# A change to a kernel

A Trainium2 kernel in raw Bass. Each change is traced through the code before it is run; then its result is given, and at the end why.

## The inputs

From the reference program:

~~~python
kernel_name = 'mk_decoder_preln_d1_seqx_r4_64c6d7'
~~~

The reference program's inputs, by name, type and shape:

~~~text
x: float32 [4, 512, 512]
itok_BxS_13_99985: int32 [4, 512]
ctx_2048: float32 [4, 512, 512]
L0_attn_Wq: float32 [512, 512]
L0_attn_bq: float32 [512]
L0_attn_Wk: float32 [512, 512]
L0_attn_bk: float32 [512]
L0_attn_Wv: float32 [512, 512]
L0_attn_bv: float32 [512]
L0_attn_Wo: float32 [512, 512]
L0_attn_bo: float32 [512]
L0_ffn_w_gate: float32 [2048, 512]
L0_ffn_w_up: float32 [2048, 512]
L0_ffn_w_down: float32 [512, 2048]
L0_ffn_ln_weight: float32 [2048]
~~~

## The kernel

This version passes the check below. Parts that the changes do not touch are left out, as marked.

~~~python
from contextlib import ExitStack
import numpy as np
import concourse.bass as bass
from concourse import mybir
F32, F32R, BF16, F16, I32 = mybir.dt.float32, mybir.dt.float32r, mybir.dt.bfloat16, mybir.dt.float16, mybir.dt.int32
ALU, ACT, AX = mybir.AluOpType, mybir.ActivationFunctionType, mybir.AxisListType
P = 128
BATCH, SEQ, D = 4, 512, 512
TOK = BATCH * SEQ
HEADS, HD = 16, 32
GH = P // HD
HG = HEADS // GH
# ... lines 13 to 22 stand in the diff
EXPERTS, VOCAB = 4, 25000
IDS_PER_EXPERT = VOCAB // EXPERTS
IDS = TOK // P
ROUTED_TILES = TOK // P + EXPERTS - 1
# ... lines 27 to 29 left out
ROUTE_COUNTED, ROUTE_STEPS = 10, 32
# ... lines 31 to 36 left out
CHK = F // FC
TILES = TOK // P
WCHUNKS = 4
CHUNK = D * F // P // WCHUNKS
# ... lines 41 to 45 left out
XQ_STEPS, HQ_STEPS = 3, 5
def attention_phase(nc, io, x1, slot_tokens, sh):
    xin = io["x"]
    with ExitStack() as ctx:
        def sb(name, shape, dt=F32):
            return ctx.enter_context(nc.sbuf_tensor(name, shape, dt))
        def ps(name, shape, dt=F32):
            return ctx.enter_context(nc.psum_tensor(name, shape, dt))
        def sem(name):
            return ctx.enter_context(nc.semaphore(name))
        ident, rows, expert_of = sh["ident"], sh["rows"], sh["expert_of"]
# ... lines 57 to 61 left out
        bq_sb, bk_sb = sb("bq_sb", [P, HG]), sb("bk_sb", [P, HG])
        bv_sb, bo_sb = sb("bv_sb", [P, D]), sb("bo_sb", [P, D])
        ident_bf = sb("ident_bf", [P, P], BF16)
        window_mask = sb("window_mask", [P, P], BF16)
        minus_half = sb("minus_half", [P, TT])
        one_col = sb("one_col", [P, 1])
        bn_st = sb("bn_st", [P, TT, 6])
        bn_mv = sb("bn_mv", [P, TT, 2])
# ... lines 70 to 77 stand in the diff
        norm = sb("norm", [P, SEQ])
        probs = sb("probs", [P, 2 * GH * SEQ + GH * BAND])
        sinks = sb("sinks", [P, GH, SINKS])
        sinks_T = sb("sinks_T", [GH * SINKS, 2, P])
        v_sinks = sb("v_sinks", [GH * SINKS, HG, GH * HD])
        aT_hi, aT_lo = sb("aT_hi", [P, HG, SEQ], F32R), sb("aT_lo", [P, HG, SEQ], F32R)
# ... lines 84 to 88 left out
        above = sb("above", [P, EXPERTS + 1, IDS])
        chosen = sb("chosen", [P, EXPERTS, IDS])
        in_row = sb("in_row", [P, EXPERTS, IDS])
        row_total = sb("row_total", [P, EXPERTS])
        before, ones = norm[:, 0:P], norm[:, P:2 * P]
# ... lines 94 to 102 left out
        slot = sb("slot", [P, IDS], I32)
# ... lines 104 to 110 left out
        reached = sb("reached", [P, EXPERTS - 1, ROUTED_TILES])
        expert_f = sb("expert_f", [P, ROUTED_TILES])
        s_ps = ps("s_ps", [P, GH, SEQ])
        pT_ps = ps("pT_ps", [P, 2, GH * P])
        pv_ps = ps("pv_ps", [P, SEQ])
        side_ps = ps("side_ps", [P, SEQ])
        w_loaded = {n: sem(f"w{n}_loaded") for n in "qkvo"}
        bias_loaded, wide_bias_loaded, biases_ready = sem("bias_loaded"), sem("wide_bias_loaded"), sem("biases_ready")
        consts_ready, w_hi_ready, w_lo_ready = sem("consts_ready"), sem("w_hi_ready"), sem("w_lo_ready")
# ... lines 120 to 126 stand in the diff
        sinks_gathered = sem("sinks_gathered")
        v_sinks_cleared, v_sinks_loaded = sem("v_sinks_cleared"), sem("v_sinks_loaded")
        v_moved, c_split, rows_clipped = sem("v_moved"), sem("c_split"), sem("rows_clipped")
        c_loaded = [sem(f"c_loaded{n}") for n in range(EXPERTS)]
        piece_loaded, piece_done = sem("piece_loaded"), sem("piece_done")
        ids_loaded, route, counted, route_consts = sem("ids_loaded"), sem("route"), sem("counted"), sem("route_consts")
        list_cleared, list_written, list_loaded = sem("list_cleared"), sem("list_written"), sem("list_loaded")
        scores_ready, max_ready, exp_done = sem("scores_ready"), sem("max_ready"), sem("exp_done")
# ... lines 135 to 141 left out
        def slots_of(qt):
            sink, kts, _ = blocks(qt)
            return kts[:2] + (["sink"] if sink else []) + kts[2:] + (["rinv"] if qt == TT - 1 else [])
        def width(qt):
            sink, kts, _ = blocks(qt)
            return SINKS * sink + P * len(kts)
        SLOTS = 4
# ... lines 149 to 156 stand in the diff
            return b * (GU * SLOTS) + (g * TT + qt) * SLOTS + k
        def copies_before(b, g, qt, k):
# ... lines 159 to 165 stand in the diff
        TURNED = {(1, 3): "X0", (2, 0): "X1", (2, 1): "X2", (2, 2): "X3"}
        def taken(b, name):
            return name not in LATE if b == 0 else name in LAST if b == BATCH - 1 else True
        def round_of(b, kinds):
            names = AHEAD if b < 0 else [n for n in IN_ROUND if taken(b, n)]
            return [n for n in names if n[0] in kinds]
        def nth(b, name, kinds="XQKVO"):
            return sum(len(round_of(r, kinds)) for r in range(-1, b)) + round_of(b, kinds).index(name) + 1
        def nth_in(b, g, name, kinds="XQKVO"):
            return nth(b if g else -1, name, kinds)
        def heads_of(g, name):
            return int(name[1]) + (HG if g >= 2 else 0)
        def projected(b, g, qt):
            name = PROJECTED[g].split()[qt]
            return None if name == "-" or (g and not taken(b, name)) else name
        def turned(b, g, qt):
# ... lines 182 to 188 stand in the diff
        stage = {"q": weights[0], "k": weights[1], "v": v_next, "o": xres}
        with nc.Block() as block:
            @block.sync
            def _(sp):
                for t in range(TT):
                    sp.dma_start(xn[:, t, :], xin[t * P:t * P + P, :]).then_inc(first_loaded[t], 16)
                for n in "qkvo":
                    sp.dma_start(stage[n][:], io[f"w{n}"].rearrange("(k p) n -> p k n", p=P)).then_inc(w_loaded[n], 16)
                    if n == "q":
                        sp.dma_start(tid[:], io["tid"].rearrange("(p t) one -> p (t one)", p=P)).then_inc(ids_loaded, 16)
                        sp.dma_start(bq_sb[:], io["bq"]).then_inc(bias_loaded, 16)
# ... lines 200 to 215 stand in the diff
                        sp.dma_start(v_sinks[SINKS * h:SINKS * h + SINKS, :, HD * h:HD * h + HD], heads[:, :, h, :])\
                            .then_inc(v_sinks_loaded, 16)
                def load_piece(b, n):
                    if b or n:
                        sp.wait_ge(piece_done, b * PIECES + n)
                    cols = slice(n % 2 * CHUNK // 2, n % 2 * CHUNK // 2 + CHUNK // 2)
                    sp.dma_start(w_piece[:], io["w_ffn"][bass.ds(b * WCHUNKS + n // 2, 1), :, cols].rearrange("one p n -> p (one n)"))\
                        .then_inc(piece_loaded, 16)
                def load_expert(n):
                    sp.dma_start((xn, v_next)[n % 2][:], io["c"][SPLIT_ORDER[n]].rearrange("(k p) n -> p k n", p=P))\
                        .then_inc(c_loaded[n], 16)
                def load_x(b):
                    sp.dma_start(xn[:], xin[b * SEQ:b * SEQ + SEQ, :].rearrange("(t p) d -> p t d", p=P)).then_inc(x_loaded, 16)
# ... lines 229 to 265 stand in the diff
                sp.dma_start(rows[:], slot_tokens.rearrange("(p s) one -> p (s one)", p=P)).then_inc(list_loaded, 16)
                batch(BATCH - 1, True)
                for t in range(TT):
                    sp.wait_ge(x1_ready, t + 1)
                    sp.dma_start(x1[(BATCH - 1) * SEQ + t * P:(BATCH - 1) * SEQ + t * P + P, :], xres[:, t, :]).then_inc(last_stored, 16)
                sp.wait_ge(last_stored, TT * 16)
                sp.wait_ge(list_loaded, 16)
            @block.gpsimd
            def _(pool):
                nc.gpsimd.memset(ident[:], 0.0).then_inc(consts_ready, 1)
                nc.gpsimd.memset(ident_bf[:], 0.0).then_inc(consts_ready, 1)
                nc.gpsimd.memset(window_mask[:], 0.0).then_inc(consts_ready, 1)
# ... lines 278 to 286 left out
                nc.gpsimd.memset(ones, 1.0).then_inc(route_consts, 1)
                nc.gpsimd.memset(before, 1.0).then_inc(route_consts, 1)
# ... lines 289 to 305 left out
                def split(b, g):
                    pool.wait_ge(attn_ready, b * HG + g + 1)
                    if g == HG:
                        pool.wait_ge(side_left, nth(b + 1, "O3"))
                    nc.gpsimd.tensor_tensor(aT_hi[:, g % HG, :], norm[:], one_col[:].to_broadcast([P, SEQ]), ALU.mult)\
                        .then_inc(attn_hi_ready, 1)
                    pool.wait_ge(attn_hi_ready, b * HG + g + 1)
                    nc.gpsimd.tensor_tensor(aT_lo[:, g % HG, :], norm[:], aT_hi[:, g % HG, :].bitcast(F32), ALU.subtract)\
                        .then_inc(attn_split, 1)
                rstds(0)
                pool.wait_ge(list_cleared, 16)
                pool.wait_ge(route, ROUTE_STEPS)
# ... lines 318 to 330 left out
                def expert_hi(n):
                    e = SPLIT_ORDER[n]
                    pool.wait_ge(c_loaded[n], 16)
                    if e != PLACE["v"]:
                        pool.wait_ge(side_done, nth(BATCH - 1, "K3"))
                    nc.gpsimd.tensor_tensor(place(sh["w_hi"], e), (xn, v_next)[n % 2][:],
                                            one_col[:].unsqueeze(2).to_broadcast([P, DK, D]), ALU.mult).then_inc(c_split, 1)
                def expert_lo(n):
                    e = SPLIT_ORDER[n]
                    pool.wait_ge(c_split, 2 * n + 1)
                    nc.gpsimd.tensor_tensor(place(sh["w_lo"], e), (xn, v_next)[n % 2][:], place(sh["w_hi"], e).bitcast(F32),
                                            ALU.subtract).then_inc(c_split, 1)
                def add_bo(b):
                    pool.wait_ge(wide_bias_loaded, 32)
# ... lines 345 to 376 left out
                split(b, 2)
# ... lines 378 to 380 left out
                split(b, 3)
            @block.scalar
            def _(act):
                nc.scalar.preload_act_table(ACT.Exp)
                def weight_hi(i, n):
                    act.wait_ge(w_loaded[n], 16)
                    nc.scalar.activation(w_hi[n][:], stage[n][:], ACT.Identity, scale=SCALE if n == "q" else 1.0)\
                        .then_inc(w_hi_ready, 1)
                def x_hi(r, t, bank):
# ... lines 390 to 411 stand in the diff
                    for h in (2 * s, 2 * s + 1):
                        nc.scalar.activation(weights[qt][:, h, at:at + width(qt)], s_ps[:, h, 0:width(qt)], ACT.Exp,
                                             bias=neg_max[:, qt % 2, h:h + 1],
                                             accum_out=sums[:, g % 2, qt, h:h + 1]).then_inc(exp_done, 1)
                def copy_slot(b, g, qt, k):
                    act.wait_ge(slot_transposed, slots_before(b, g, qt, k) + 1)
                    slot = slots_of(qt)[k]
                    if slot == "sink":
                        out, turned_p = sinks_T[:, QUERY_PLACE[qt] % 2, :], pT_ps[0:GH * SINKS, 0, 0:P]
                    else:
                        a, z = columns(qt, slot)
                        out, turned_p = weights[qt][:, :, a:z], pT_ps[:, 0, :].rearrange("p (h n) -> p h n", h=GH)
                    nc.scalar.activation(out, turned_p, ACT.Identity).then_inc(slot_copied[0], 1)
                def unit(b, g, qt, last):
                    nxt = (g, qt + 1) if qt + 1 < TT else (g + 1, 0)
                    more = not (last and nxt == (HG, 0))
                    copy_slot(b, g, qt, 0)
                    if more:
                        exps(b, *nxt, 0)
                        exps(b, *nxt, 1)
# ... lines 432 to 438 stand in the diff
                    if g and not last and qt % 2:
                        n = 2 * (g - 1) + qt // 2
                        act.wait_ge(piece_loaded, b * (16 * PIECES) + 16 * n + 16)
                        nc.scalar.activation(w_piece[:], w_piece[:], ACT.Abs,
# ... lines 443 to 450 stand in the diff
                    for g in range(1, HG if last else HG + 1):
                        for qt in range(TT):
                            unit(b, g, qt, last)
# ... lines 454 to 457 left out
            def _(dve):
# ... lines 459 to 464 left out
                def variance_of(b, t):
                    nc.vector.bn_aggr(bn_mv[:, t, :], bn_st[:, t, :]).then_inc(stats_done, 1)
                    dve.wait_ge(stats_done, b * TT + t + 1)
                    nc.vector.tensor_scalar(var_eps[:, t:t + 1], bn_mv[:, t, 1:2], LN_EPS, None, ALU.add).then_inc(eps_added, 1)
                def normalize(b, t):
                    dve.wait_ge(rstd_ready, b + 1)
                    nc.vector.tensor_scalar(xn[:, t, :], xn[:, t, :], bn_mv[:, t, 0:1], rstd[:, t:t + 1],
                                            ALU.subtract, ALU.mult).then_inc(xn_ready, 1)
                def weight_lo(i, n):
                    dve.wait_ge(w_hi_ready, i + 1)
                    nc.vector.scalar_tensor_tensor(w_lo[n][:], stage[n][:], SCALE if n == "q" else 1.0,
                                                   w_hi[n][:].bitcast(F32), ALU.mult, ALU.subtract).then_inc(w_lo_ready, 1)
                def x_lo(r, t, bank):
                    dve.wait_ge(side_hi, nth(r, f"X{t}", "XQK"))
# ... lines 479 to 489 stand in the diff
                def x1_of(b, t, bank, done):
                    dve.wait_ge(bo_added, b * TT + TT)
                    nc.vector.tensor_tensor(xres[:, t, :], bank, xres[:, t, :], ALU.add).then_inc(done, 1)
                done = [0]
                def then(instruction):
                    done[0] += 1
                    instruction.then_inc(route, 1)
                    dve.wait_ge(route, done[0])
# ... lines 498 to 509 left out
                nc.vector.tensor_scalar(bq_sb[:], bq_sb[:], SCALE, None, ALU.mult).then_inc(biases_ready, 1)
                dve.wait_ge(biases_ready, 1)
                weight_lo(2, "v")
                qk_lo(0, "Q", nth(-1, "Q0", "XQK"))
                qk_lo(0, "K", nth(-1, "K0", "XQK"), pT_ps[:, 0, :])
# ... lines 515 to 520 left out
                then(nc.vector.memset(above[:, EXPERTS, :], 0.0))
                for e in range(1, EXPERTS):
                    then(nc.vector.tensor_scalar(above[:, e, :], tid_f[:], float(e * IDS_PER_EXPERT), None, ALU.is_ge))
                then(nc.vector.tensor_tensor(chosen[:], above[:, 0:EXPERTS, :], above[:, 1:EXPERTS + 1, :], ALU.subtract))
                then(nc.vector.tensor_reduce(row_total[:], chosen[:], AX.X, ALU.add))
# ... lines 526 to 536 stand in the diff
                                            AX.X, ALU.max, negate=True).then_inc(max_ready, 1)
                def invert(b, g):
                    dve.wait_ge(exp_done, units_before(b, g + 1, 0) * GH)
                    if g:
                        dve.wait_ge(rinv_widened, b * HG + g)
                    nc.vector.reciprocal(rinv[:], sums[:, g % 2]).then_inc(rinv_ready, 1)
                def attn_of(b, g):
                    dve.wait_ge(slot_copied[1], copies_before(b, g, TT - 1, SLOTS - 1) + 1)
                    dve.wait_ge(heads_done, b * HG + g + 1)
                    nc.vector.tensor_tensor(norm[:], pv_ps[:], norm[:], ALU.mult).then_inc(attn_ready, 1)
                def copy_slot(b, g, qt, k):
                    slot = slots_of(qt)[k]
                    dve.wait_ge(slot_transposed, slots_before(b, g, qt, k) + 1)
                    if slot == "rinv":
                        nc.vector.tensor_copy(norm[:], pT_ps[:, 1, :]).then_inc(slot_copied[1], 1)
# ... lines 552 to 555 left out
                def unit(b, g, qt, last):
                    nxt = (g, qt + 1) if qt + 1 < TT else (g + 1, 0)
# ... lines 558 to 575 left out
                    if qt >= 2:
                        a, z = columns(qt, "sink")
                        dve.wait_ge(exp_done, units_before(b, g, qt) * GH + GH)
# ... lines 579 to 587 left out
                    if name and name[0] == "O":
                        dve.wait_ge(side_done, nth(b, name))
# ... lines 590 to 599 left out
                    if last and (g, qt) in BO_UNITS:
# ... lines 601 to 603 left out
                        nc.vector.tensor_tensor(xres[:, t, :], xres[:, t, :], bo_sb[:], ALU.add).then_inc(bo_added, 1)
                    if last and (g, qt) == (HG - 1, 2):
                        e = SPLIT_ORDER[-1]
                        dve.wait_ge(c_split, 2 * EXPERTS - 1)
                        nc.vector.tensor_tensor(place(sh["w_lo"], e), v_next[:], place(sh["w_hi"], e).bitcast(F32), ALU.subtract)\
                            .then_inc(c_split, 1)
                    if (g, qt) == (HG, 0):
                        dve.wait_ge(side_left, nth(b, "V3"))
                        nc.vector.tensor_copy(v_sb[:], v_next[:]).then_inc(v_moved, 1)
# ... lines 613 to 616 left out
                then(nc.vector.tensor_reduce(tiles_of[:], tile_full[:], AX.X, ALU.add))
                then(nc.vector.memset(first_tile[:], 0.0))
                then(nc.vector.tensor_tensor_scan(first_tile[:, 1:EXPERTS + 1], ones[:, 0:EXPERTS], tiles_of[:], 0.0,
                                                  ALU.mult, ALU.add))
                then(nc.vector.scalar_tensor_tensor(base[:], first_tile[:, 0:EXPERTS], float(P), counts[:, 0, :], ALU.mult, ALU.add))
                then(nc.vector.tensor_tensor(rank[:], in_row[:], base[:].unsqueeze(2).to_broadcast([P, EXPERTS, IDS]), ALU.add))
                then(nc.vector.scalar_tensor_tensor(rank[:], rank[:], -1.0, chosen[:], ALU.add, ALU.mult))
                then(nc.vector.tensor_reduce(slot_f[:], rank[:].rearrange("p e t -> p t e"), AX.X, ALU.add))
                then(nc.vector.tensor_copy(slot[:], slot_f[:]))
                then(nc.vector.tensor_scalar(slot_tile[:], slot[:], P.bit_length() - 1, None, ALU.arith_shift_right))
                then(nc.vector.tensor_scalar(slot_row[:], slot[:], P - 1, None, ALU.bitwise_and))
                then(nc.vector.scalar_tensor_tensor(slot_at[:], slot_row[:], float(ROUTED_TILES), slot_tile[:], ALU.mult, ALU.add))
                for e in range(1, EXPERTS):
                    then(nc.vector.tensor_scalar(reached[:, e - 1, :], tile_no_f[:], first_tile[:, e:e + 1], None, ALU.is_ge))
# ... lines 631 to 638 stand in the diff
                    for g in range(1, HG if last else HG + 1):
                        for qt in range(TT):
                            unit(b, g, qt, last)
                for b in range(BATCH - 1):
# ... lines 643 to 646 left out
                nc.vector.tensor_scalar(sh["rows_from"][:], rows[:], float(TOK - 1), None, ALU.min).then_inc(rows_clipped, 1)
                attn_of(b, HG - 1)
                for t in range(TT):
                    dve.wait_ge(o_projected, t + 1)
                    x1_of(b, t, s_ps[:, t, :], x1_ready)
            @block.tensor
            def _(pe):
# ... lines 654 to 662 left out
                def project(name, out, blocks_):
                    i = int(name[1])
                    rows, cols = slice(i * P, i * P + P), slice(i * P, i * P + P)
                    if name[0] == "O":
                        rows = place_of(i)
                    steps = []
                    for k in blocks_:
                        if name[0] in "QK":
                            n = name[0].lower()
                            steps.append(((w_hi[n][:, k, cols], w_lo[n][:, k, cols]), (xT_hi[:, k, :], xT_lo[:, k, :])))
                        elif name[0] == "V":
                            steps.append(((xT_hi[:, k, rows], xT_lo[:, k, rows]), (w_hi["v"][:, k, :], w_lo["v"][:, k, :])))
                        else:
                            steps.append(((aT_hi[:, k, rows], aT_lo[:, k, rows]), (w_hi["o"][:, k, :], w_lo["o"][:, k, :])))
                    return product(out, steps, blocks_[0] == 0, blocks_[-1] == DK - 1)
                def side(b, number, name):
                    pe.wait_ge(side_left, number - 1)
                    if name[0] == "X":
                        pe.wait_ge(xn_ready, (b + 1) * TT + int(name[1]) + 1)
                        transpose_x(int(name[1]), side_ps).then_inc(side_done, 1)
                    elif name == "O0":
                        pe.wait_ge(attn_split, (b + 1) * HG - 1)
                        project(name, side_ps[:], whole[:-1])
                        pe.wait_ge(attn_split, (b + 1) * HG)
# ... lines 687 to 713 stand in the diff
                        pe.wait_ge(slot_copied[k % 2], copies_before(b, g, qt, k))
                    if k == 0:
                        pe.wait_ge(exp_done, units_before(b, g, qt) * GH + GH)
                    if slot == "rinv":
                        pe.wait_ge(rinv_widened, b * HG + g + 1)
                        for t in range(TT):
                            last = nc.tensor.transpose(pT_ps[:, 1, place_of(t)], norm[:, t * P:t * P + P], ident[:])
                    elif slot == "sink":
                        pe.wait_ge(sinks_gathered, 2 * (b * HG + g) + qt - 1)
                        last = nc.tensor.transpose(pT_ps[0:GH * SINKS, 0, 0:P], sinks[:].rearrange("p h n -> p (h n)"), ident[:])
                    else:
                        a, z = columns(qt, slot)
                        for h in range(GH):
                            last = nc.tensor.transpose(pT_ps[:, k % 2, h * P:h * P + P], weights[qt][:, h, a:z], ident[:])
# ... lines 728 to 731 left out
                def attend(b, g, pair, slot, first, final):
# ... lines 733 to 735 left out
                    if slot == "sink":
                        pe.wait_ge(v_sinks_loaded, 16 * GH * (b + 1 + (g == HG)))
# ... lines 738 to 742 left out
                    for h in range(GH):
                        f = (g % HG * GH + h) * HD
                        p = PAIR[pair][:, :, h, a:z] if both else weights[pair][:, h, a:z]
                        last = nc.tensor.matmul(pv_ps[HD * h:HD * h + HD, to], v_sb[:, slot, f:f + HD], p,
                                                start=first, stop=final, tile_position=(0, HD * h))
                    return last
                def attend_pair(b, g, pair):
# ... lines 750 to 753 left out
                    slots = [2, 1, 3, "sink"] if pair else slots_of(pair)
                    for n, slot in enumerate(slots):
                        last = attend(b, g, pair, slot, n == 0, n + 1 == len(slots))
                    if pair:
                        last.then_inc(heads_done, 1)
# ... lines 759 to 766 stand in the diff
                    if name:
                        side(b, nth_in(b, g, name), name)
                    transpose_slot(b, g, qt, 2)
                    transpose_slot(b, g, qt, 3)
# ... lines 771 to 773 left out
                    if name:
                        side(b, nth(b, name), name)
                pe.wait_ge(consts_ready, 8)
                for t in range(TT):
                    pe.wait_ge(xn_ready, t + 1)
                    transpose_x(t, s_ps[:, t, :]).then_inc(side_done, 1)
                pe.wait_ge(side_left, nth(-1, "X3"))
                whole = list(range(DK))
                pe.wait_ge(w_lo_ready, 1)
# ... lines 783 to 804 stand in the diff
                    for g in range(1, HG if last else HG + 1):
                        for qt in range(TT):
                            unit(b, g, qt, last)
# ... lines 808 to 810 left out
                pe.wait_ge(exp_done, BATCH * GU * GH)
                pe.wait_ge(attn_split, BATCH * HG - 1)
                for t in range(TT):
                    project(f"O{t}", s_ps[:, t, :], whole[:-1])
                pe.wait_ge(attn_split, BATCH * HG)
                for t in range(TT):
                    project(f"O{t}", s_ps[:, t, :], whole[-1:]).then_inc(o_projected, 1)
def expert_phase(nc, io, x1, x2, sh):
    with ExitStack() as ctx:
        def sb(name, shape, dt=F32):
            return ctx.enter_context(nc.sbuf_tensor(name, shape, dt))
        def ps(name, shape, dt=F32):
            return ctx.enter_context(nc.psum_tensor(name, shape, dt))
        def sem(name):
            return ctx.enter_context(nc.semaphore(name))
        ident, rows, expert_of = sh["ident"], sh["rows"], sh["expert_of"]
# ... lines 827 to 867 left out
        assert sum(chunk_of(s) is not None for s in range(ROUTED_TILES)) == CHUNKS
        def one(s):
            return bass.ds(s, 1)
        with nc.Block() as block:
            @block.sync
            def _(sp):
                sp.wait_ge(gathered[1], 16)
                for n in range(CHUNKS):
                    if n >= STAGES:
                        sp.wait_ge(w_clipped, n - STAGES + 1)
                    sp.dma_start(w_stage[:, stage_of(n), :], io["w_ffn"][n]).then_inc(w_loaded[stage_of(n)], 16)
# ... lines 879 to 914 left out
            def _(act):
                nc.scalar.preload_act_table(ACT.Silu)
                def xT_hi_of(s):
                    act.wait_ge(xn_transposed, s + 1)
                    nc.scalar.activation(xT_hi[:], xT_ps[:], ACT.Identity).then_inc(xT_hi_ready, 1)
# ... lines 920 to 928 left out
                for s in range(ROUTED_TILES):
# ... lines 930 to 938 left out
                    nc.scalar.activation(aT_hi[:], aT_ps[:], ACT.Identity).then_inc(aT_hi_ready, 1)
            @block.vector
            def _(dve):
# ... lines 942 to 945 left out
                def variance_of(s):
# ... lines 947 to 949 left out
                    nc.vector.tensor_scalar(var_eps[:, h:h + 1], bn_mv[:, h, 1:2], LN_EPS, None, ALU.add).then_inc(eps_added, 1)
                def normalize(s):
                    h = s % 2
                    dve.wait_ge(rstd_ready, s + 1)
                    nc.vector.tensor_scalar(xn[:, h, :], xg[s], bn_mv[:, h, 0:1], rstd[:, h:h + 1],
                                            ALU.subtract, ALU.mult).then_inc(xn_ready, 1)
                def xT_lo_of(s):
                    dve.wait_ge(xT_hi_ready, s + 1)
                    nc.vector.tensor_tensor(xT_lo[:], xT_ps[:], xT_hi[:].bitcast(F32), ALU.subtract).then_inc(xT_lo_ready, 1)
                def x2_of(s):
                    dve.wait_ge(y_ready, s + 1)
                    nc.vector.tensor_tensor(xg[s], y_ps[:], xg[s], ALU.add).then_inc(x2_ready, 1)
                def clip(n):
                    tern = w_tern[:, n, :]
                    dve.wait_ge(w_shifted, n + 1)
                    nc.vector.tensor_scalar(tern, w_stage[:, stage_of(n), :], -ROUND, 1.0, ALU.add, ALU.min).then_inc(w_clipped, 1)
                    dve.wait_ge(w_clipped, n + 1)
                    nc.vector.tensor_scalar(tern, tern, -1.0, None, ALU.max).then_inc(w_ready, 1)
                nc.vector.tensor_reduce(abs_row[:], abs_sum[:].rearrange("p n w -> p w n"), AX.X, ALU.add).then_inc(row_summed, 1)
# ... lines 969 to 980 left out
                for s in range(ROUTED_TILES):
# ... lines 982 to 993 left out
                    nc.vector.tensor_tensor(aT_lo[:], aT_ps[:], aT_hi[:].bitcast(F32), ALU.subtract).then_inc(aT_lo_ready, 1)
# ... lines 995 to 1001 left out
            def _(pe):
# ... lines 1003 to 1009 left out
                def expert_product(out, hi, lo, first):
                    n = 0
                    for k in range(DK):
                        at = bass.ds(first + k, 1)
# ... lines 1014 to 1042 left out
def ffn_phase(nc, io, x2, y, sh):
    with ExitStack() as ctx:
        def sb(name, shape, dt=F32):
            return ctx.enter_context(nc.sbuf_tensor(name, shape, dt))
        def ps(name, shape, dt=F32):
            return ctx.enter_context(nc.psum_tensor(name, shape, dt))
        def sem(name):
            return ctx.enter_context(nc.semaphore(name))
# ... lines 1051 to 1099 left out
        HALF = F // HALVES
# ... lines 1101 to 1105 left out
        with nc.Block() as block:
            @block.sync
            def _(sp):
                for t in range(2):
                    sp.dma_start(xt[t], x2[t * P:t * P + P, :]).then_inc(x_loaded[t], 16)
                sp.dma_start(ln_w[:], io["ln_w"].to_broadcast([P, F])).then_inc(lnw_loaded, 16)
                for t in range(2, len(homes)):
                    sp.dma_start(xt[t], x2[t * P:t * P + P, :]).then_inc(x_loaded[t], 16)
                for t in range(TILES):
                    m = t % len(homes)
                    sp.wait_ge(x_loaded[m], t // len(homes) * 16 + 16)
                    sp.wait_ge(y_ready, t + 1)
                    sp.dma_start(y[t * P:t * P + P, :], xt[t]).then_inc(y_stored[m], 16)
                    if inside(t + len(homes)):
                        sp.wait_ge(y_stored[m], t // len(homes) * 16 + 16)
                        sp.dma_start(xt[t + len(homes)], x2[(t + len(homes)) * P:(t + len(homes)) * P + P, :]).then_inc(x_loaded[m], 16)
                for m in range(len(homes)):
                    sp.wait_ge(y_stored[m], 16 * len(range(m, TILES, len(homes))))
# ... lines 1124 to 1163 left out
            def _(act):
# ... lines 1165 to 1173 left out
                def xqT_of(t):
                    act.wait_ge(xq_transposed, t + 1)
                    nc.scalar.activation(xqT[:, t % 2], xT_ps[:], ACT.Identity, bias=minus_offset[:]).then_inc(xqT_ready, 1)
# ... lines 1177 to 1197 left out
                for t in range(TILES):
                    before = inside(t - 1)
# ... lines 1200 to 1221 left out
            def _(dve):
# ... lines 1223 to 1226 left out
                def variance_of(t):
# ... lines 1228 to 1231 left out
                    nc.vector.tensor_scalar(var_eps[:, i:i + 1], bn_mv[:, i, 1:2], LN_EPS, None, ALU.add).then_inc(eps_added, 1)
# ... lines 1233 to 1240 left out
                def scale_x(t):
                    at = t * XQ_STEPS
                    dve.wait_ge(xq_step, at + 1)
# ... lines 1244 to 1246 left out
                    dve.wait_ge(xq_step, at + 2)
                    nc.vector.reciprocal(x_inv[:], x_max127[:]).then_inc(xq_step, 1)
                def quantize_x(t):
# ... lines 1250 to 1252 left out
                    nc.vector.tensor_scalar(xq_big[:], xn[:], x_inv[:], CODE, ALU.mult, ALU.add).then_inc(xq_ready, 1)
# ... lines 1254 to 1264 left out
                def sum_squares(t):
                    dve.wait_ge(sq_ready, (t + 1) * HALVES)
                    nc.vector.tensor_reduce(h_ss[:], h_sq[:, t % 2, :], AX.X, ALU.add).then_inc(ss_ready, 1)
                    dve.wait_ge(ss_ready, t + 1)
                    nc.vector.tensor_scalar(h_var[:], h_ss[:], 1.0 / F, RMS_EPS, ALU.mult, ALU.add).then_inc(h_var_ready, 1)
                def scale_h(t):
                    i = t % 2
                    at = t * HQ_STEPS
                    dve.wait_ge(hw_max_ready, (t + 1) * HALVES)
                    nc.vector.tensor_reduce(h_top[:], hw_max[:, i, :], AX.X, ALU.max).then_inc(hq_step, 1)
                    dve.wait_ge(hq_step, at + 1)
                    dve.wait_ge(rms_ready, t + 1)
                    nc.vector.tensor_scalar(h_max[:], h_top[:], h_rms[:], Q_EPS, ALU.mult, ALU.max).then_inc(hq_step, 1)
                    dve.wait_ge(hq_step, at + 2)
# ... lines 1279 to 1281 left out
                    dve.wait_ge(hq_step, at + 4)
                    nc.vector.tensor_scalar(h_mul[:], h_inv[:], h_rms[:], QMAX, ALU.mult, ALU.mult).then_inc(hq_step, 1)
                def quantize_h(t):
                    i = t % 2
                    dve.wait_ge(hq_step, (t + 1) * HQ_STEPS)
                    for n in range(HALVES):
                        cols = slice(n * HALF, n * HALF + HALF)
# ... lines 1289 to 1292 left out
                def y_of(t):
                    dve.wait_ge(y_summed, t + 1)
                    nc.vector.scalar_tensor_tensor(xt[t], y_ps[:], y_scale[:, t % 2:t % 2 + 1], xt[t],
                                                   ALU.mult, ALU.add).then_inc(y_ready, 1)
# ... lines 1297 to 1342 left out
            def _(pe):
# ... lines 1344 to 1349 left out
                def gate_up(t, c):
                    cols = slice(c * CHK, c * CHK + CHK)
# ... lines 1352 to 1379 left out
                for t in range(TILES):
                    before = inside(t - 1)
# ... lines 1382 to 1451 left out
~~~

## The check

Each version is built for the chip and then run in the instruction-level simulator with its race detector on. The run must end, and the outputs must be finite and agree with the reference within bounds. A version can fail by a data race, a semaphore race, a deadlock, NaN or inf, wrong values, a read of memory that it has not written, or a refusal by the build. The simulator fills memory that was never written with NaN and refuses most reads of bytes that still belong to an earlier tile.

## Change 1, to the kernel above

~~~diff
--- before.py
+++ after.py
@@ -13,10 +13,10 @@
 DK = D // P
 TT = SEQ // P
 UNITS = HG * TT
-KST = 3 * HD
 SINKS = 4
 SCALE = HD ** -0.5
 BAND = SINKS + 3 * P
+KEYS = 2 * (SINKS + 2 * P)
 QUERY_PLACE = (0, 1, 3, 2)
 BANNED = -1e30
 LN_EPS = 1e-5
@@ -70,8 +70,8 @@
         var_eps, rstd = sb("var_eps", [P, TT]), sb("rstd", [P, TT])
         xT_hi, xT_lo = w_hi["x"], w_lo["x"]
         v_sb = sb("v_sb", [P, TT, D])
-        qk_parts = sb("qk_parts", [P, 4, SEQ], F32R)
-        qk_stack = [sb(f"qk_stack{i}", [KST, GH, 2, SEQ], F32R) for i in range(2)]
+        q_hi, q_lo = sb("q_hi", [P, HG, SEQ], F32R), sb("q_lo", [P, HG, SEQ], F32R)
+        k_hi, k_lo = sb("k_hi", [P, HG, KEYS], F32R), sb("k_lo", [P, HG, KEYS], F32R)
         neg_max = sb("neg_max", [P, 2, GH])
         sums = sb("sums", [P, 2, TT, GH])
         rinv = sb("rinv", [P, TT, GH])
@@ -120,7 +120,6 @@
         first_loaded = [sem(f"first_loaded{t}") for t in range(TT)]
         x_loaded, xres_loaded = sem("x_loaded"), sem("xres_loaded")
         x1_stored, last_stored = sem("x1_stored"), sem("last_stored")
-        stacked = [sem("stacked0"), sem("stacked1")]
         stats_step, stats_done, eps_added = sem("stats_step"), sem("stats_done"), sem("eps_added")
         rstd_ready, xn_ready = sem("rstd_ready"), sem("xn_ready")
         side_done, side_hi, side_left = sem("side_done"), sem("side_hi"), sem("side_left")
@@ -149,8 +148,10 @@
         assert all(len(slots_of(qt)) == SLOTS for qt in range(TT))
         GU = HG * TT
         def columns(qt, slot):
-            at = (BAND - width(qt) if qt >= 2 else 0) if slot == "sink" else P * slot - (P - SINKS if qt >= 2 else 0)
-            return at, at + (SINKS if slot == "sink" else P)
+            if slot == "sink":
+                return P, P + SINKS
+            at = P * slot if qt < 2 else 0 if slot == 1 else P * slot - (P - SINKS)
+            return at, at + P
         def place_of(qt):
             return slice(QUERY_PLACE[qt] * P, QUERY_PLACE[qt] * P + P)
         def slots_before(b, g, qt, k):
@@ -159,7 +160,7 @@
             return b * (GU * SLOTS // 2) + (g * TT + qt) * (SLOTS // 2) + k // 2
         def units_before(b, g, qt):
             return b * GU + g * TT + qt
-        AHEAD = "X0 X1 X2 X3 Q0 K0 V0 V1 V2 Q1 K1 V3 Q2 K2".split()
+        AHEAD = "X0 X1 X2 X3 Q0 K0 Q1 K1 V0 V1 V2 V3 Q2 K2".split()
         IN_ROUND = "O2 O3 Q3 K3 X0 V0 X1 V1 X2 V2 X3 Q0 K0 V3 Q1 K1 O0 Q2 K2 O1".split()
         LATE, LAST = ("O2", "O3"), ("O2", "O3", "Q3", "K3")
         PROJECTED = ("V3 Q2 K2 -", "O2 O3 Q3 K3", "V0 V1 V2 Q0", "K0 V3 Q1 K1", "O0 Q2 K2 O1")
@@ -182,7 +183,15 @@
             return TURNED.get((g, qt)) if b < BATCH - 1 else None
         def batch_of(b, name):
             return b - 1 if name in LATE else b
-        STACK_INC = 16 * 3 * GH
+        def keys_projected(b, g):
+            return nth(b if g == HG - 1 else b - 1, f"K{g}")
+        def in_key_order(keys):
+            return keys.rearrange("p (u n) -> p u n", u=2)[:, :, SINKS:]
+        def key_columns(keys, rows, g, qt):
+            if qt < 2:
+                return in_key_order(keys[rows, g, :])
+            return keys[rows, g, KEYS - width(qt):KEYS]
+        v_banks = (pT_ps[:, 0, :], pT_ps[:, 1, :], side_ps[:])
         PAIR = {0: probs[:, 0:2 * GH * SEQ].rearrange("p (u h n) -> p u h n", u=2, h=GH),
                 2: probs[:, 2 * GH * (SEQ - BAND // 2):].rearrange("p (u h n) -> p u h n", u=2, h=GH)}
         weights = {qt: PAIR[qt // 2 * 2][:, QUERY_PLACE[qt] % 2] for qt in range(TT)}
@@ -200,16 +209,8 @@
                         sp.dma_start(bk_sb[:], io["bk"]).then_inc(bias_loaded, 16)
                 for t, n in ((bv_sb, "bv"), (bo_sb, "bo")):
                     sp.dma_start(t[:], io[n].to_broadcast([P, D])).then_inc(wide_bias_loaded, 16)
-                def stack(b, g, k_number):
-                    sp.wait_ge(side_left, k_number)
-                    for part, (q_part, k_part) in enumerate(((0, 2), (1, 2), (0, 3))):
-                        for h in range(GH):
-                            sp.dma_start(qk_stack[g % 2][HD * part:HD * part + HD, h, :, :].bitcast(F32),
-                                         qk_parts[HD * h:HD * h + HD, q_part:k_part + 1:k_part - q_part, :].bitcast(F32))\
-                                .then_inc(stacked[g % 2], 16)
                 sp.wait_ge(route_consts, 6)
                 sp.dma_start(slot_tokens.rearrange("(p s) one -> p (s one)", p=P), no_token[:]).then_inc(list_cleared, 16)
-                stack(0, 0, nth(-1, "K0"))
                 def place_sinks():
                     for h in range(GH):
                         heads = v_sb[0:SINKS, 0, :].rearrange("p (g h d) -> p g h d", g=HG, h=GH)
@@ -229,37 +230,30 @@
                 def batch(b, last):
                     if last:
                         load_expert(1)
-                        stack(b, 3, nth(b, "K3"))
                         for n in range(2, EXPERTS):
                             sp.wait_ge(c_split, 2 * (n - 1))
                             load_expert(n)
                     else:
-                        load_piece(b, 1)
-                        stack(b, 3, nth(b, "K3"))
-                        load_piece(b, 2)
-                        load_piece(b, 3)
-                        stack(b, 4, nth(b, "K0"))
-                        load_piece(b, 4)
+                        for n in range(1, 5):
+                            load_piece(b, n)
+                        sp.wait_ge(side_left, nth(b, "X3"))
                         if b + 2 < BATCH:
                             load_x(b + 2)
                         else:
                             load_expert(0)
                         load_piece(b, 5)
-                        stack(b, 5, nth(b, "K1"))
                         load_piece(b, 6)
                         sp.wait_ge(v_moved, b + 1)
                         place_sinks()
                         load_piece(b, 7)
-                        stack(b + 1, 2, nth(b, "K2"))
                         if b + 2 < BATCH:
                             load_piece(b + 1, 0)
+                load_piece(0, 0)
+                sp.wait_ge(side_left, nth(-1, "X3"))
+                load_x(1)
                 sp.wait_ge(v_sinks_cleared, 1)
                 sp.wait_ge(side_left, nth(-1, "V0"))
                 place_sinks()
-                load_x(1)
-                load_piece(0, 0)
-                stack(0, 1, nth(-1, "K1"))
-                stack(0, 2, nth(-1, "K2"))
                 for b in range(BATCH - 1):
                     batch(b, False)
                 sp.wait_ge(list_written, 16 * IDS)
@@ -390,22 +384,27 @@
                     act.wait_ge(side_done, nth(r, f"X{t}"))
                     nc.scalar.activation(xT_hi[:, :, t * P:t * P + P], bank.rearrange("p (k c) -> p k c", k=DK),
                                          ACT.Identity).then_inc(side_hi, 1)
-                def qk_hi(b, g, n, number, bank=side_ps[:]):
-                    j = "QK".index(n)
+                def qk_hi(g, n, number, bank=side_ps[:]):
+                    at = g % HG
                     act.wait_ge(side_done, number)
-                    if g and j == 0:
-                        act.wait_ge(stacked[(g - 1) % 2], b * 2 * STACK_INC + ((g - 1) // 2 + 1) * STACK_INC)
-                    nc.scalar.activation(qk_parts[:, 2 * j, :], bank, ACT.Identity,
-                                         bias=(bq_sb, bk_sb)[j][:, g % HG:g % HG + 1]).then_inc(side_hi, 1)
+                    if n == "Q":
+                        nc.scalar.activation(q_hi[:, at, :], bank, ACT.Identity, bias=bq_sb[:, at:at + 1]).then_inc(side_hi, 1)
+                    else:
+                        nc.scalar.activation(in_key_order(k_hi[:, at, :]), bank.rearrange("p (u n) -> p u n", u=2), ACT.Identity,
+                                             bias=bk_sb[:, at:at + 1])
+                        nc.scalar.activation(k_hi[:, at, KEYS // 2:KEYS // 2 + SINKS], bank[:, 0:SINKS], ACT.Identity,
+                                             bias=bk_sb[:, at:at + 1]).then_inc(side_hi, 1)
                 weight_hi(0, "q")
                 for t in range(TT):
                     x_hi(-1, t, s_ps[:, t, :])
                 weight_hi(1, "k")
                 weight_hi(2, "v")
                 act.wait_ge(biases_ready, 1)
-                qk_hi(0, 0, "Q", nth(-1, "Q0"))
-                qk_hi(0, 0, "K", nth(-1, "K0"), pT_ps[:, 0, :])
+                qk_hi(0, "Q", nth(-1, "Q0"))
+                qk_hi(0, "K", nth(-1, "K0"), pT_ps[:, 0, :])
                 weight_hi(3, "o")
+                qk_hi(1, "Q", nth(-1, "Q1"), pT_ps[:, 1, :])
+                qk_hi(1, "K", nth(-1, "K1"))
                 def exps(b, g, qt, s):
                     act.wait_ge(max_ready, units_before(b, g, qt) * 2 + s + 1)
                     at = BAND - width(qt) if qt >= 2 else 0
@@ -432,7 +431,7 @@
                     copy_slot(b, g, qt, 2)
                     name = projected(b, g, qt)
                     if name and name[0] in "QK":
-                        qk_hi(b, heads_of(g, name), name[0], nth_in(b, g, name))
+                        qk_hi(heads_of(g, name), name[0], nth_in(b, g, name))
                     name = turned(b, g, qt)
                     if name:
                         x_hi(b, int(name[1]), side_ps[:])
@@ -443,8 +442,6 @@
                                              accum_out=abs_sum[:, n, bass.ds(b, 1)]).then_inc(piece_done, 1)
                 exps(0, 0, 0, 0)
                 exps(0, 0, 0, 1)
-                qk_hi(0, 1, "Q", nth(-1, "Q1"))
-                qk_hi(0, 1, "K", nth(-1, "K1"), pT_ps[:, 1, :])
                 for qt in range(TT):
                     unit(0, 0, qt, False)
                 def batch(b, last):
@@ -479,11 +476,19 @@
                     nc.vector.tensor_tensor(xT_lo[:, :, t * P:t * P + P], bank.rearrange("p (k c) -> p k c", k=DK),
                                             xT_hi[:, :, t * P:t * P + P].bitcast(F32), ALU.subtract).then_inc(side_left, 1)
                 def qk_lo(g, n, hi_number, bank=side_ps[:]):
-                    j = "QK".index(n)
+                    at = g % HG
                     dve.wait_ge(side_hi, hi_number)
-                    nc.vector.scalar_tensor_tensor(qk_parts[:, 2 * j + 1, :], bank, (bq_sb, bk_sb)[j][:, g % HG:g % HG + 1],
-                                                   qk_parts[:, 2 * j, :].bitcast(F32), ALU.add, ALU.subtract)\
-                        .then_inc(side_left, 1)
+                    if n == "Q":
+                        nc.vector.scalar_tensor_tensor(q_lo[:, at, :], bank, bq_sb[:, at:at + 1], q_hi[:, at, :].bitcast(F32),
+                                                       ALU.add, ALU.subtract).then_inc(side_left, 1)
+                    else:
+                        nc.vector.scalar_tensor_tensor(in_key_order(k_lo[:, at, :]), bank.rearrange("p (u n) -> p u n", u=2),
+                                                       bk_sb[:, at:at + 1], in_key_order(k_hi[:, at, :]).bitcast(F32),
+                                                       ALU.add, ALU.subtract)
+                        sinks_at = slice(KEYS // 2, KEYS // 2 + SINKS)
+                        nc.vector.scalar_tensor_tensor(k_lo[:, at, sinks_at], bank[:, 0:SINKS], bk_sb[:, at:at + 1],
+                                                       k_hi[:, at, sinks_at].bitcast(F32), ALU.add, ALU.subtract)\
+                            .then_inc(side_left, 1)
                 def v_of(r, t, bank, out):
                     dve.wait_ge(side_done, nth(r, f"V{t}"))
                     nc.vector.tensor_tensor(out[:, t, :], bank, bv_sb[:], ALU.add).then_inc(side_left, 1)
@@ -526,11 +531,10 @@
                 for e in range(EXPERTS):
                     then(nc.vector.tensor_tensor_scan(in_row[:, e, :], ones[:, 0:IDS], chosen[:, e, :], 0.0, ALU.mult, ALU.add))
                 weight_lo(3, "o")
+                qk_lo(1, "Q", nth(-1, "Q1", "XQK"), pT_ps[:, 1, :])
+                qk_lo(1, "K", nth(-1, "K1", "XQK"))
                 dve.wait_ge(counted, 1)
                 then(nc.vector.tensor_copy(counts[:], pv_ps[:, 0:2 * EXPERTS].rearrange("p (n e) -> p n e", n=2)))
-                dve.wait_ge(wide_bias_loaded, 32)
-                for t in range(TT - 1):
-                    v_of(-1, t, s_ps[:, t, :], v_sb)
                 def maxima(b, g, qt, s):
                     dve.wait_ge(scores_ready, units_before(b, g, qt) * 2 + s + 1)
                     nc.vector.tensor_reduce(neg_max[:, qt % 2, 2 * s:2 * s + 2], s_ps[:, 2 * s:2 * s + 2, 0:width(qt)],
@@ -631,8 +635,9 @@
                 then(nc.vector.tensor_reduce(expert_f[:], reached[:].rearrange("p e t -> p t e"), AX.X, ALU.add))
                 then(nc.vector.tensor_scalar(expert_of[:], expert_f[:], float(DK), None, ALU.mult))
                 assert done[0] == ROUTE_STEPS
-                qk_lo(1, "Q", nth(-1, "Q1", "XQK"))
-                qk_lo(1, "K", nth(-1, "K1", "XQK"), pT_ps[:, 1, :])
+                dve.wait_ge(wide_bias_loaded, 32)
+                for t, bank in enumerate(v_banks):
+                    v_of(-1, t, bank, v_sb)
                 for qt in range(TT):
                     unit(0, 0, qt, False)
                 def batch(b, last):
@@ -687,27 +692,27 @@
                         project(name, side_ps[:], whole[-1:]).then_inc(side_done, 1)
                     else:
                         project(name, side_ps[:], whole).then_inc(side_done, 1)
-                def scores(b, g, qt, s):
+                def scores(b, g, qt):
                     sink, kts, masked = blocks(qt)
-                    at = SINKS * sink
-                    st = qk_stack[g % 2]
-                    if qt == 0 and s == 0:
-                        pe.wait_ge(stacked[g % 2], b * 2 * STACK_INC + (g // 2 + 1) * STACK_INC)
-                    if (g, qt) == (0, 0):
-                        pe.wait_ge(side_left, nth(-1, f"V{s + 1}"))
-                    else:
-                        pe.wait_ge(exp_done, units_before(b, g, qt) * GH - GH + 2 * s + 2)
-                    for h in (2 * s, 2 * s + 1):
-                        q = st[:, h, 0, qt * P:qt * P + P]
-                        last = nc.tensor.matmul(s_ps[:, h, at:width(qt)], q, st[:, h, 1, kts[0] * P:SEQ],
-                                                start=True, stop=not (sink or masked))
-                        if sink:
-                            last = nc.tensor.matmul(s_ps[:, h, 0:SINKS], q, st[:, h, 1, 0:SINKS], start=False, stop=not masked)
-                        if masked:
-                            free = 0 if sink else SINKS
-                            last = nc.tensor.matmul(s_ps[:, h, at + free:at + P], ident_bf[:], window_mask[:, free:P],
-                                                    start=False, stop=True)
-                    last.then_inc(scores_ready, 1)
+                    if qt == 0:
+                        pe.wait_ge(side_left, keys_projected(b, g))
+                    if units_before(b, g, qt):
+                        pe.wait_ge(exp_done, units_before(b, g, qt) * GH)
+                    cols = slice(qt * P, qt * P + P)
+                    for n, (q, k) in enumerate(((q_hi, k_hi), (q_hi, k_lo), (q_lo, k_hi))):
+                        for h in range(GH):
+                            rows = slice(HD * h, HD * h + HD)
+                            last = nc.tensor.matmul(s_ps[:, h, 0:width(qt)], q[rows, g, cols], key_columns(k, rows, g, qt),
+                                                    start=(n == 0), stop=(n == 2 and not masked), tile_position=(HD * h, 0))
+                    if not masked:
+                        last.then_inc(scores_ready, 2)
+                        return
+                    at = SINKS if qt == TT - 1 else 0
+                    free = SINKS if qt == 1 else 0
+                    for h in range(GH):
+                        last = nc.tensor.matmul(s_ps[:, h, at + free:at + P], ident_bf[:], window_mask[:, free:P], start=False, stop=True)
+                        if h % 2:
+                            last.then_inc(scores_ready, 1)
                 def transpose_slot(b, g, qt, k):
                     slot = slots_of(qt)[k]
                     if copies_before(b, g, qt, k):
@@ -759,8 +764,7 @@
                 def unit(b, g, qt, last):
                     nxt = (g, qt + 1) if qt + 1 < TT else (g + 1, 0)
                     if not (last and nxt == (HG, 0)):
-                        scores(b, *nxt, 0)
-                        scores(b, *nxt, 1)
+                        scores(b, *nxt) if nxt[0] < HG else scores(b + 1, 0, 0)
                     transpose_slot(b, g, qt, 0)
                     transpose_slot(b, g, qt, 1)
                     name = projected(b, g, qt)
@@ -783,22 +787,20 @@
                 project("Q0", side_ps[:], whole).then_inc(side_done, 1)
                 pe.wait_ge(w_lo_ready, 2)
                 project("K0", pT_ps[:, 0, :], whole).then_inc(side_done, 1)
+                project("Q1", pT_ps[:, 1, :], whole).then_inc(side_done, 1)
+                pe.wait_ge(side_left, nth(-1, "Q0"))
+                project("K1", side_ps[:], whole).then_inc(side_done, 1)
+                pe.wait_ge(route, ROUTE_COUNTED)
+                nc.tensor.matmul(pv_ps[:, 0:EXPERTS], before, row_total[:], start=True, stop=True)
+                nc.tensor.matmul(pv_ps[:, EXPERTS:2 * EXPERTS], ones, row_total[:], start=True, stop=True).then_inc(counted, 1)
+                scores(0, 0, 0)
                 pe.wait_ge(w_lo_ready, 3)
-                for t in range(TT - 1):
-                    project(f"V{t}", s_ps[:, t, :], whole).then_inc(side_done, 1)
-                    if t == 1:
-                        pe.wait_ge(route, ROUTE_COUNTED)
-                        nc.tensor.matmul(pv_ps[:, 0:EXPERTS], before, row_total[:], start=True, stop=True)
-                        nc.tensor.matmul(pv_ps[:, EXPERTS:2 * EXPERTS], ones, row_total[:], start=True, stop=True)\
-                            .then_inc(counted, 1)
-                scores(0, 0, 0, 0)
-                scores(0, 0, 0, 1)
-                pe.wait_ge(side_left, nth(-1, "Q0"))
-                project("Q1", side_ps[:], whole).then_inc(side_done, 1)
-                project("K1", pT_ps[:, 1, :], whole).then_inc(side_done, 1)
+                for t, (bank, left) in enumerate(zip(v_banks, ("K0", "Q1", "K1"))):
+                    pe.wait_ge(side_left, nth(-1, left))
+                    project(f"V{t}", bank, whole).then_inc(side_done, 1)
                 pe.wait_ge(w_lo_ready, 4)
                 pe.wait_ge(route, ROUTE_COUNTED + 1)
-                pe.wait_ge(side_left, nth(-1, "K1"))
+                pe.wait_ge(side_left, nth(-1, "V1"))
                 for qt in range(TT):
                     unit(0, 0, qt, False)
                 def batch(b, last):
~~~

### Trace

1. The hunks, in order.
 - Constants: KST goes; KEYS = 2*(4+256) = 520.
 - SBUF: qk_parts and qk_stack go; q_hi, q_lo [P,4,512] and k_hi, k_lo [P,4,520] arrive, F32R.
 - Semaphores `stacked` go.
 - `columns` is rewritten; AHEAD is reordered; keys_projected, in_key_order, key_columns and v_banks are new.
 - sync: stack() calls are removed; X3 waits stand before load_x.
 - scalar: qk_hi writes q_hi/k_hi, with two instructions for K; the Q1/K1 calls move earlier.
 - vector: qk_lo likewise; V0..V2 move to pT_ps/side_ps banks after routing.
 - tensor: scores becomes one call per unit with row tiles; the prologue is reordered.

2. SBUF space. Before, per partition: qk_parts 4*512*4 = 8192 bytes; qk_stack two of 4*2*512*4 = 16384, so 32768. Total 40960. After: q 2*8192 = 16384, k 2*4*520*4 = 16640, total 33024. The use shrinks by 7936 bytes, so space closes.

3. Key layout. In a k row, u=0 covers columns 0..259 and u=1 covers 260..519. in_key_order drops the first 4 of each: keys 0..255 at 4..259, keys 256..511 at 264..519. Columns 260..263 take keys 0..3. Columns 0..3 are never written. Does a read reach them? For qt<2, in_key_order reads all 512 keys if width(qt)=512. For qt>=2, key_columns reads KEYS-width to 520. BAND = 388 = 4+3*128, so width(2) is 388 if three key tiles plus sinks: columns 132..519, which are keys 128..255, sinks, keys 256..511. For qt=3, width is 4+256 = 260: columns 260..519, sinks then keys 256..511. Columns 0..3 stay out.
 The new `columns` for qt=2: slot 1 at 0..127, sink at 128..131, slot 2 at 256-124 = 132, slot 3 at 260..387. This matches. For qt=3, the sink should be at 0 in score order, but `columns` returns P.

4. Is the qt=3 sink misplaced? exps writes weights[qt][:, h, at:at+width] with at = BAND-width = 128 for qt=3. So the sink lands at 128..131, slot 2 at 132, slot 3 at 260. `columns` agrees for both. For qt=2 at is 0. The QUERY_PLACE pair shares columns, which serves `both`. The PAIR 2 layout is unchanged. Width with qt<2: old `st[:, h, 1, kts[0]*P:SEQ]` against s_ps[at:width] with sink false gives kts starting at 0, if width is 512; probs has 2*GH*SEQ for that pair, so 512.

5. Mask positions. For qt=3, at = SINKS and free = 0: columns 4..131, keys 256..383. That is the first block of that band, as in the old code (at+0 : at+P). For qt=1, old code with no sink had at=0, free=SINKS: columns 4..127, the same. For qt=2, the old at was 4 and the first tile was slot 1. New at=0, free=0: columns 0..127, keys 128..255. The whole window mask falls on slot 1, as before. qt=0 is either masked or not; with old free=SINKS if masked and sink false. New free is 0 for qt=0, but query tile 0 sees keys 0..511 with a window reaching back, and slots_of(0) has all four; a masked first tile at qt 0 is not implied. The blocks() lines are left out. The shape kts (four tiles for 0 and 1, three for 2, two for 3) suggests that qt=1, 2, 3 mask keys older than the window; qt=0 has none older. That closes.

6. Row tiles and PSUM. The product loop issues for n, for h: row group 32h, K=32, M=128, N=width, out s_ps[:, h]. s_ps is [P,4,512] F32, so each h has its own bank. Different row tiles writing one bank at once would collide; here each row tile keeps its own bank. Then the mask matmul is a full K=128 with ident_bf over the same bank h. Does it overlap row tile h of the n=2 pass? The PSUM page of the Trainium skill warns about two row tiles of one tiling mode; a full-array matmul needs every row group, and matmuls complete in program order by the tensor engine page. Accumulation: n=0 start, n=1 none, n=2 stop, then mask start=False. Per bank one group; it accumulates correctly. tile_position (32h, 0) matches operands starting at partition 32h, output partition 0.
 Rows q[rows, g, cols] is 2-D; key_columns for qt<2 yields [32,2,256]: `keys[rows, g, :]` is [32,520], rearranged. Output [128,512] against a moving [32,2,256]: the count is 512. Whether the builder wants equal shapes is unseen; the old moving form was 1-D.

7. Unmasked then_inc(scores_ready, 2): maxima waits units*2+s+1, so totals agree. One inc of 2 on the last matmul of h=3; earlier matmuls finish first in order. Masked: incs at h=1 and h=3. Does PE write bank 2 while DVE reads banks 0,1? Different banks.

8. WAR on s_ps: scores waits exp_done ≥ units*4, so all four exps of the former unit. Maxima precede exps by max_ready. For unit 0, s_ps last held X3: PE waited side_left nth(-1,"X3"), which is x_lo done. x_hi precedes x_lo. V0..V2 no longer use s_ps. Closed.

9. Prologue banks and numbers. AHEAD: X0-3 = 1..4, Q0 5, K0 6, Q1 7, K1 8, V0 9, V1 10, V2 11, V3 12, Q2 13, K2 14. side_done order on PE: Q0 (side), K0 (pT0), Q1 (pT1), wait side_left 5, K1 (side): 8. V0 in pT0 after left≥6, V1 in pT1 after 7, V2 in side after 8. DVE order: qk_lo Q0, K0, then weight_lo o, Q1, K1, then V0..V2: side_left follows. ACT order: Q0, K0, weight_hi o, Q1, K1: side_hi 5..8 in XQK numbering: Q0 5, K0 6, Q1 7, K1 8. Good.
 Deadlock: K1 on PE needs left 5, fed early. route counted: DVE row_total precedes; DVE waits qk_lo Q1/K1 before `counted`; PE's Q1, K1 precede the counted matmul and wait nothing from later DVE. qk_lo K1 needs ACT K1, which needs K1 done. ACT weight_hi o waits w_loaded["o"], loaded up front. scores(0,0,0) waits side_left nth(-1,"K0")=6: keys_projected(0,0) uses b-1. Closed. V0..V2 need w_lo_ready 3, given early.

10. V banks against unit(0,0,0). PE waits side_left nth(-1,"V1")=10 before units. unit first issues scores(0,0,1), waiting exp_done 4, then transpose slot 0 into pT0, slot 1 into pT1; V0, V1 left. V2 in side_ps: side() waits number-1 = 11 for V3. attend on v_sb V0..V2 comes later; attend_pair's waits are in left-out lines 750 to 753. The first unit calls side V3 after waiting left 11, so V0..V2 are in v_sb before attends.

11. place_sinks waits side_left V0 = 9. Does DVE reach V0 without SP? It waits wide_bias_loaded, already issued. But the routing tail before it may need list_cleared and list writes: list_cleared is issued before. Pool waits route ROUTE_STEPS before its list writes. load_x(1) waits X3 left = 4: xn read by transposes is done. No cycle.

12. keys_projected in steady state. g=1: nth(b-1,"K1"); for b=0, 8. g=2: nth(-1,"K2")=14; Q2 before it. g=3: nth(b,"K3"). g=4 (next batch): scores(b+1,0,0), keys_projected(b+1,0)= nth(b,"K0"). PROJECTED index 2 holds Q0 at (2,3) and K0 at (3,0), so K0 is done by (3,0), before scores at (3,3). g=3 requested at unit (2,3): K3 done in (1,3). g=2 requested at (1,3): K2 of the prologue at (0,2). g=1 next batch at (4,3), requesting b+1's g=1: K1 at (3,3). HG is range 1..HG, so unit (4,qt) is batch b+1's group 0, and scores(b,4,1) is called as nxt=(4,1).

13. Check that: nxt[0]=4 ≥ HG: `scores(b, *nxt) if nxt[0] < HG else scores(b + 1, 0, 0)`. The unit loop on PE runs `for g in range(1, HG if last else HG + 1)` with HG = 16//4 = 4, so g reaches 4 with qt 0..3. By hand:
 - unit(0,3,3): nxt=(4,0) gives scores(1,0,0), correct.
 - unit(0,4,0): nxt=(4,1), and 4 < 4 is false, so scores(1,0,0) is issued again, not qt=1.
 - unit(0,4,1) and unit(0,4,2): scores(1,0,0) again.
 - unit(0,4,3): nxt=(5,0), again scores(1,0,0), where group 1 of batch 1 is due.
 This corrects step 12, which assumed scores(b,4,1).

14. What orders the repeated writes? Each waits `exp_done` ≥ units_before(1,0,0)*GH = 16*4 = 64. That value is met after unit (3,3). At unit (0,4,1) the banks of s_ps hold scores that ACT's exps(…4,1) still read, reaching exp_done 72; a correct wait would be 72. Could other waits cover it? In unit (4,0) ACT runs copy_slot 0, then exps for (4,1), then copy_slot 2. PE's slot 2 transpose waits only for slot_copied[0] covering slot 0, which precedes those exps; slot 3 waits DVE's slot 1 copy. The next wait on exps of (4,1) is transpose_slot k==0 in unit (4,1), after the scores call. The attend waits in lines 733 to 742 are left out in part, but likely no attend in unit (4,0) waits for its slot 2 copy. So a start=True matmul can rewrite a bank that ACT reads. The PSUM page of the Trainium skill states that such an access on the same bank and quadrant is a collision error with wrong data.

15. Counts: each repeat still adds 2 to scores_ready (qt=0 unmasked), so the stream does not stall there. Even without overlap, units 1..3 of group 0 would use query tile 0's scores and the first unit of group 1 would use group 0's: finite, wrong values. The bank overwrite is unordered while the run is under way, ahead of the output comparison.

16. The forecast is failure. The wrong index in scores is certain; its lost exp_done wait leaves s_ps open to a race during batch 0's group-4 units, which the race detector should meet before wrong values are compared. Wrong values are the second candidate.

Verdict before the run: it fails with a data race (chance of passing: 4 in 100).

### Result

The version failed with a data race.

~~~text
PsumBankConflict: PSUM bank conflict (core 0): PE WRITE(s_ps) and the earlier Activation READ(s_ps) both use PSUM bank 0, partitions 0-31, and nothing orders them: the earlier instruction is Activation instruction #138 and engine PE is only synchronized with Activation instructions through #137.
Prior Instruction I-636 : ACT Activation wait:S[max_ready]>=35 out=[dt.float32@probs_set+2048:[[5648, 128], [1, 512]], dt.float32@sums_set+4:[[32, 128], [1, 1]]] in=[dt.float32@s_ps_set:[[2048, 128], [1, 512]], dt.float32@neg_max_set+4:[[8, 128], [1, 1]], 1, 0] func=ActivationFunctionType.Exp  update:S[exp_done]++1
Current Instruction I-3431 :  PE Matmult wait:S[exp_done]>=64 out=[dt.float32@s_ps_set:[[2048, 128], [1, 512]]] in=[dt.float32r@k_hi_set+4:[[2080, 32], [260, 2], [1, 256]], dt.float32r@q_hi_set:[[2048, 32], [1, 128]]] start_tensor_calc=True stop_tensor_calc=False tile_size=(32, 128) tile_position=(0, 0) 
~~~

## Trying a fix

Steps 13 and 14 found it. Activation's `max_ready` >= 35 is 17*2+1, the head-0 exp of unit (0,4,1); PE's `exp_done` >= 64 and `q_hi` at column 0 are a repeated `scores(1, 0, 0)`. The repair must carry `qt` across the batch boundary and fold groups 4 and 5.

~~~diff
--- before.py
+++ after.py
@@ -765,5 +765,5 @@
                     nxt = (g, qt + 1) if qt + 1 < TT else (g + 1, 0)
                     if not (last and nxt == (HG, 0)):
-                        scores(b, *nxt) if nxt[0] < HG else scores(b + 1, 0, 0)
+                        scores(b + nxt[0] // HG, nxt[0] % HG, nxt[1])
                     transpose_slot(b, g, qt, 0)
                     transpose_slot(b, g, qt, 1)
~~~

Units (0,4,0) to (0,4,3) now issue scores (1,0,1), (1,0,2), (1,0,3) and (1,1,0), waiting for `exp_done` 68, 72, 76 and 80. That matches the exps. For (1,1,0) the key wait is `nth(0, "K1")`, projected in unit (0,3,3), so no cycle appears. The remaining risk is a fault in later batches, in the reordered `load_x` and `load_piece` calls or in values, which the first run never reached. Chance of passing: 82 in 100.

The patched version passed the check.

The run confirms that the advancing `scores` call removes the conflict and that all four batches end with values in bounds; the patched version was not run on a chip. The patch cures the fault, adds no extra order and gives up nothing of the change. In the forecast, "which the first run never reached" is false for `load_piece(0, 0)` and `load_x(1)`: Activation waits for that piece in unit (0,1,1), and in unit (0,1,3) its `x_hi` takes the first tile that `load_x(1)` brought.

## Why change 1 failed

A bank of `s_ps` may take a unit's scores only after the exp of the unit before has read that bank, so index and wait have to advance together. The rule comes from the code and the message. The old `scores(b, *nxt, 0)` protected the banks by taking the running unit in group 4 too. A chip is harmed as well: query tile 0's scores would serve tiles 1 to 3, and where the write and the read meet in time, the PSUM page of the Trainium skill calls it a collision.

The trace in hindsight. The forecast was right. Step 13 decided it by running `nxt` through group 4, and step 14 named the lost wait.

Step 12 is false in "scores(b,4,1) is called": with b = 0 the call is `scores(1, 0, 0)`, as step 13 itself corrected. The same holds for its claim that (4,3) requests group 1 of the next batch. Its "PROJECTED index 2 holds" is true of Q0 alone: K0 stands in index 3.

Step 8 is false in "Closed" for these repeated calls: their wait does not cover the exps of the former unit, as step 14 found. Step 6's "n=2 stop" holds only for unmasked units; in masked ones the mask matmul carries the stop.

Step 5 (`blocks`), the attend part of step 10 and step 14's view of the attend waits rested on left-out lines. The message settles that no hidden wait covered the exp. It also shows that the [32,2,256] moving operand was built.

The second fault named, wrong values from repeated tile 0 scores (step 15), was not seen, because the race ended the run first; the patched version lacks it.

To carry over. When a scheduling call that looks one unit ahead is rewritten with a wrap-around branch, run the branch for every trip of the loop past the wrap, and check that the index and the wait value still advance with each trip.
